# Re-timing of the batch loop: PSUM bank order in the seven-product blocks, the cross-partition maximum, and placement of the image-token attention steps in the last two trips

A Trainium2 kernel in Tile, reviewed for correctness before it was run.

## The reference

~~~python
import numpy as np
import jax
import jax.numpy as jnp
def _softmax(x, axis=-1):
    return jax.nn.softmax(x, axis=axis)
def _gelu(x):
    return jax.nn.gelu(x, approximate=True)
def _silu(x):
    return jax.nn.silu(x)
def _sigmoid(x):
    return jax.nn.sigmoid(x)
def _layernorm(x, axis=-1, eps=1e-05):
    m = jnp.mean(x, axis=axis, keepdims=True)
    v = jnp.var(x, axis=axis, keepdims=True)
    return (x - m) / jnp.sqrt(v + eps)
def _scatter_add(tgt, idx, src, axis=0):
    return tgt.at[idx].add(src)
def _segment_sum(src, seg, n):
    return jax.ops.segment_sum(src, seg, n)
kernel_name = 'mk_xattn_seq_d1_seqx_r2_59d396'
def setup_inputs(seed: int=0):
    np.random.seed(seed)
    _w = jnp.asarray
    def _rec_inputs():
        import jax
        import jax.numpy as jnp
        _rk = jax.random.key(seed)
        x = -0.0001548 + 1 * jax.random.normal(jax.random.fold_in(_rk, 1), (16, 100, 640), jnp.float32)
        _lenS = 100 - jax.random.randint(jax.random.fold_in(_rk, 7), (16,), 0, max(1, 100 // 4) + 1, jnp.int32)
        _lenS2 = 722 - jax.random.randint(jax.random.fold_in(_rk, 8), (16,), 0, max(1, 722 // 4) + 1, jnp.int32)
        _ctx_768P = jax.random.normal(jax.random.fold_in(_rk, 11), (16, 16, 384), jnp.float32)
        _ctx_768c = jax.random.dirichlet(jax.random.fold_in(_rk, 511), 0.3 * jnp.ones((16,), jnp.float32), (16, 722))
        _ctx_768t = jnp.einsum('bsk,bkd->bsd', _ctx_768c, _ctx_768P)
        _ctx_768t = _ctx_768t * jax.lax.rsqrt(jnp.mean(jnp.square(_ctx_768t)) + 1e-12) * 0.953939
        ctx_768 = 0.00141353 + 0.998943 * (_ctx_768t + 0.3 * jax.random.normal(jax.random.fold_in(_rk, 611), (16, 722, 384), jnp.float32))
        return (x, ctx_768)
    x, ctx_768 = _rec_inputs()
    def _L0_xattn_setup():
        import jax, jax.numpy as jnp
        import numpy as np
        HEADS = 8
        NUM_TOKENS = 4
        CROSS_ATTENTION_DIM = 384
        def _mha(q, k, v, heads=HEADS):
            B, Sq, H = q.shape
            Sk = k.shape[1]
            d = H // heads
            qh = q.reshape(B, Sq, heads, d).transpose(0, 2, 1, 3)
            kh = k.reshape(B, Sk, heads, d).transpose(0, 2, 1, 3)
            vh = v.reshape(B, Sk, heads, d).transpose(0, 2, 1, 3)
            scores = jnp.einsum('bhqd,bhkd->bhqk', qh, kh) * jnp.asarray(d, q.dtype) ** (-0.5)
            probs = jax.nn.softmax(scores, axis=-1)
            out = jnp.einsum('bhqk,bhkd->bhqd', probs, vh)
            return out.transpose(0, 2, 1, 3).reshape(B, Sq, H)
        key = jax.random.key(seed)
        ks = jax.random.split(key, 10)
        B, S, H, CAD, T = (4, 512, 640, CROSS_ATTENTION_DIM, NUM_TOKENS)
        sc = 0.02
        return {'hidden_states': jax.random.normal(ks[0], (B, S, H), jnp.float32), 'encoder_hidden_states': jax.random.normal(ks[1], (B, 77 + T, CAD), jnp.float32), 'Wq': jax.random.normal(ks[2], (H, H), jnp.float32) * sc, 'Wk': jax.random.normal(ks[3], (CAD, H), jnp.float32) * sc, 'Wv': jax.random.normal(ks[4], (CAD, H), jnp.float32) * sc, 'Wq_ca': jax.random.normal(ks[5], (T, H), jnp.float32) * sc, 'Wk_ca': jax.random.normal(ks[6], (CAD, H), jnp.float32) * sc, 'Wv_ca': jax.random.normal(ks[7], (CAD, H), jnp.float32) * sc, 'Wout': jax.random.normal(ks[8], (H, H), jnp.float32) * sc, 'b_out': jnp.zeros((H,), jnp.float32)}
    _L0_xattn_all = _L0_xattn_setup()
    _L0_xattn_in = {k: v for k, v in _L0_xattn_all.items() if k in ('Wq', 'Wk', 'Wv', 'Wq_ca', 'Wk_ca', 'Wv_ca', 'Wout', 'b_out')}
    del _L0_xattn_all
    return {'x': x, 'ctx_768': ctx_768, 'L0_xattn_Wq': _L0_xattn_in['Wq'], 'L0_xattn_Wk': _L0_xattn_in['Wk'], 'L0_xattn_Wv': _L0_xattn_in['Wv'], 'L0_xattn_Wq_ca': _L0_xattn_in['Wq_ca'], 'L0_xattn_Wk_ca': _L0_xattn_in['Wk_ca'], 'L0_xattn_Wv_ca': _L0_xattn_in['Wv_ca'], 'L0_xattn_Wout': _L0_xattn_in['Wout'], 'L0_xattn_b_out': _L0_xattn_in['b_out']}
def reference(x, ctx_768, L0_xattn_Wq, L0_xattn_Wk, L0_xattn_Wv, L0_xattn_Wq_ca, L0_xattn_Wk_ca, L0_xattn_Wv_ca, L0_xattn_Wout, L0_xattn_b_out):
    import jax
    import jax.numpy as jnp
    def _L0_xattn_ref(hidden_states, encoder_hidden_states, Wq, Wk, Wv, Wq_ca, Wk_ca, Wv_ca, Wout, b_out):
        import jax, jax.numpy as jnp
        import numpy as np
        HEADS = 8
        NUM_TOKENS = 4
        CROSS_ATTENTION_DIM = 384
        def _mha(q, k, v, heads=HEADS):
            B, Sq, H = q.shape
            Sk = k.shape[1]
            d = H // heads
            qh = q.reshape(B, Sq, heads, d).transpose(0, 2, 1, 3)
            kh = k.reshape(B, Sk, heads, d).transpose(0, 2, 1, 3)
            vh = v.reshape(B, Sk, heads, d).transpose(0, 2, 1, 3)
            scores = jnp.einsum('bhqd,bhkd->bhqk', qh, kh) * jnp.asarray(d, q.dtype) ** (-0.5)
            probs = jax.nn.softmax(scores, axis=-1)
            out = jnp.einsum('bhqk,bhkd->bhqd', probs, vh)
            return out.transpose(0, 2, 1, 3).reshape(B, Sq, H)
        residual = hidden_states
        unet_size = residual.shape[1]
        end_pos = encoder_hidden_states.shape[1] - NUM_TOKENS
        enc = encoder_hidden_states[:, :end_pos, :]
        ca = encoder_hidden_states[:, end_pos:, :]
        query = hidden_states @ Wq
        keyt = enc @ Wk
        valt = enc @ Wv
        hs = _mha(query, keyt, valt)
        ca_q1 = jnp.einsum('btc,th->bch', ca, Wq_ca)
        indices = np.linspace(0, CROSS_ATTENTION_DIM - 1, unet_size).astype(np.int64)
        ca_q1 = ca_q1[:, indices, :]
        ca_hs1 = _mha(ca_q1, residual, residual)
        ca_q2 = ca_hs1 @ Wq
        ca_k2 = ca @ Wk_ca
        ca_v2 = ca @ Wv_ca
        ca_hs2 = _mha(ca_q2, ca_k2, ca_v2)
        out = hs + ca_hs2
        out = out @ Wout + b_out
        out = out + residual
        return out
    x = _L0_xattn_ref(x, ctx_768, L0_xattn_Wq, L0_xattn_Wk, L0_xattn_Wv, L0_xattn_Wq_ca, L0_xattn_Wk_ca, L0_xattn_Wv_ca, L0_xattn_Wout, L0_xattn_b_out)
    return x
_drawn_inputs = setup_inputs
def setup_inputs(seed=0):
    import zlib
    import numpy as np
    out = dict(_drawn_inputs(seed))
    spreads = {'L0_xattn_b_out': (0.0, 0.1)}
    factors = {'L0_xattn_Wq': 8.0, 'L0_xattn_Wk': 8.0, 'L0_xattn_Wq_ca': 8.0, 'L0_xattn_Wk_ca': 8.0}
    for name, (base, spread) in spreads.items():
        noise = np.random.default_rng([zlib.crc32(name.encode()), seed]).standard_normal(out[name].shape)
        drawn = base * np.exp(spread * noise) if base else spread * noise
        out[name] = jnp.asarray(drawn.astype(out[name].dtype))
    for name, factor in factors.items():
        out[name] = (out[name] * factor).astype(out[name].dtype)
    return out
~~~

## The kernel before

This version passed the check below.

~~~python
from contextlib import ExitStack, nullcontext
import concourse.bass as bass
import concourse.tile as tile
from concourse import mybir
from concourse.masks import make_identity
from concourse._compat import with_exitstack
F32 = mybir.dt.float32
AF = mybir.ActivationFunctionType
ALU = mybir.AluOpType
AX = mybir.AxisListType
PSUM = bass.MemoryType.PSUM
B, S, H = 16, 100, 640
NH, D = 8, 80
CAD, T = 384, 4
SK = 722 - T
P = 128
HC = H // P
CC = CAD // P
KH = SK // 2
KC = [(u + k, P) for u in (0, KH) for k in (0, P)] + [(u + 2 * P, KH - 2 * P) for u in (0, KH)]
NP = len(KC) // 2
PAIR = [(0, 0), (1, 0), (0, 1), (1, 1), (2, 0), (2, 1)]
PC = [KC[PAIR.index((i, 0))] for i in range(NP)]
ROWS = NH * S
NB = ROWS // 32
OC = [(r, min(P, (B - 1) * S - r)) for r in range(0, (B - 1) * S, P)] + [((B - 1) * S, S)]
HT = NH * T
QC = [(0, 64), (64, S)]
QZ = [(0, 32), (32, 64), (64, 96), (96, S)]
SCALE = float(D) ** -0.5
LOW = -3.0e38
HEADS = [range(c * P // D, ((c + 1) * P - 1) // D + 1) for c in range(HC)]
NHC = max(len(r) for r in HEADS)
PIECES = []
for h in range(NH):
    lo = h * D
    while lo < (h + 1) * D:
        c = lo // P
        hi = min((h + 1) * D, (c + 1) * P)
        PIECES.append((h, c, lo - h * D, lo - c * P, hi - lo))
        lo = hi
GROUPS = [
    (0, [-1, 0, 1]),
    (2, [1, 2, 3, -1]),
    (4, [3, -1, 4]),
    (5, [-1, 4, 5, 6]),
    (8, [6, 7, -1]),
]
NG = 4
RG = 4
def packed(w, c):
    if c < 4:
        lo = (c // 2) * D + 32 * (c % 2)
        return w.rearrange("(r k) n -> r k n", r=RG)[:, lo : lo + 32]
    return w.rearrange("(h k) n -> h k n", h=NH)[:, 64:]
S1, S2, S4 = range(3)
T1, T2, T4 = range(3)
@with_exitstack
def kernel_body(
    ctx: ExitStack,
    tc: tile.TileContext,
    x: bass.AP,
    xt: bass.AP,
    enct: bass.AP,
    cat: bass.AP,
    cas: bass.AP,
    wq: bass.AP,
    wqt: bass.AP,
    wkt: bass.AP,
    wv: bass.AP,
    wqcat: bass.AP,
    wkca: bass.AP,
    wvca: bass.AP,
    wout: bass.AP,
    bout: bass.AP,
    out: bass.AP,
):
    nc = tc.nc
    const = ctx.enter_context(tc.tile_pool(name="const", bufs=1))
    inp = ctx.enter_context(tc.tile_pool(name="inp", bufs=2))
    qpool = ctx.enter_context(tc.tile_pool(name="qpool", bufs=1))
    main = ctx.enter_context(tc.tile_pool(name="main", bufs=1))
    small = ctx.enter_context(tc.tile_pool(name="small", bufs=1))
    dram = ctx.enter_context(
        tc.tile_pool(name="dram", bufs=1, space=bass.MemoryType.DRAM)
    )
    ps4 = ctx.enter_context(tc.tile_pool(name="ps4", bufs=4, space=PSUM))
    ps1 = ctx.enter_context(tc.tile_pool(name="ps1", bufs=4, space=PSUM))
    def psum4(name):
        return [
            ps4.tile([P, 512], F32, tag="ps4", name=f"{name}_{j}") for j in range(4)
        ]
    def psum1(name):
        return ps1.tile([P, 512], F32, tag="ps1", name=name)
    def wide(name):
        return main.tile([P, ROWS], F32, tag="wide", name=name, bufs=3)
    def scores_tile(name):
        return main.tile([P, 2, ROWS], F32, tag="st", name=name, bufs=NP)
    def hs_tile(name):
        return main.tile([P, H], F32, tag="hs", name=name)
    def hsT_tile(name):
        return main.tile([P, HC, P], F32, tag="hsT", name=name, bufs=2)
    def xn_tile(name):
        return main.tile([P, H], F32, tag="xn", name=name, bufs=3)
    def vb_tile(name):
        return main.tile([P, T, H], F32, tag="vb", name=name)
    def load_x(p):
        xT = inp.tile([P, 2, HC, S], F32, tag="xT", name=f"xT_{p}")
        nc.sync.dma_start(
            out=xT, in_=xt[2 * p : 2 * p + 2].rearrange("b p c s -> p b c s")
        )
        return xT
    def enc_tile(name):
        enc = inp.tile([P, CC * SK + 3 * KH], F32, tag="enc", name=name)
        return (
            enc[:, : CC * SK].rearrange("p (c k) -> p c k", c=CC),
            enc[:, CC * SK :].rearrange("p (j k) -> p j k", j=3),
        )
    def load_enc(b):
        enc = enc_tile(f"enc_{b}")
        nc.sync.dma_start(out=enc[0], in_=enct[b])
        return enc
    def in_order(dma):
        tc.keep_in_program_order(dma)
    wv_sb = const.tile([P, CC, H], F32, name="wv_sb")
    wq_sb = const.tile([P, HC, H], F32, name="wq_sb")
    wk_sb = const.tile([P, CC, H], F32, name="wk_sb")
    kT = const.tile([P, HC, SK], F32, name="kT")
    wout_sb = const.tile([P, HC, H], F32, name="wout_sb")
    bias = const.tile([P, H], F32, name="bias")
    wv2 = const.tile([P, 3, H // 2], F32, name="wv2")
    wk2 = const.tile([P, 3, 2, P], F32, name="wk2")
    wk4 = const.tile([P, P], F32, name="wk4")
    wvca_sb = enc_tile("wvca")[0][:, :, :H]
    enc = enc_tile("enc_0")
    for c in range(CC):
        in_order(nc.sync.dma_start(out=enc[0][:, c, :P], in_=enct[0][:, c, :P]))
        for cols in [slice(0, H // 2), slice(H // 2, H)] if c == 0 else [slice(0, H)]:
            nc.scalar.dma_start(
                out=wv_sb[:, c, cols], in_=wv[c * P : (c + 1) * P, cols]
            )
    for lo, hi in [(P, KH), (KH, SK)]:
        in_order(nc.sync.dma_start(out=enc[0][:, :, lo:hi], in_=enct[0][:, :, lo:hi]))
    tokens = vb_tile("tokens")
    cat_sb = tokens[:, CC, : CC * B * T].rearrange("p (c n) -> p c n", c=CC)
    wkca_sb = tokens[:, :CC, :]
    in_order(nc.sync.dma_start(out=cat_sb, in_=cat.rearrange("p c b t -> p c (b t)")))
    in_order(nc.sync.dma_start(out=wkca_sb, in_=wkca.rearrange("(c p) n -> p c n", p=P)))
    wqt_sb = wout_sb
    in_order(nc.sync.dma_start(out=wqt_sb, in_=wqt.rearrange("(c p) r -> p c r", p=P)))
    xT = inp.tile([P, 2, HC, S], F32, tag="xT", name="xT_0")
    in_order(nc.sync.dma_start(out=xT, in_=xt[0:2].rearrange("b p c s -> p b c s")))
    for c in range(HC):
        in_order(nc.sync.dma_start(out=kT[:, c, :CAD], in_=packed(wkt, c)))
    halves = [t[:, u] for t in [scores_tile(f"wq_{i}") for i in range(NP)] for u in range(2)]
    room = halves.pop()
    wq_in = [t[:, :H] for t in halves]
    for c in range(HC):
        in_order(nc.sync.dma_start(out=wq_in[c], in_=wq[c * P : (c + 1) * P]))
    in_order(nc.sync.dma_start(out=wvca_sb, in_=wvca.rearrange("(c p) n -> p c n", p=P)))
    vs = []
    for i in range(NP):
        v = const.tile([PC[i][1], 4, NH // 2, D + 1], F32, name=f"v_{i}")
        nc.gpsimd.memset(v[:, :, :, D : D + 1], 1.0)
        vs.append(v)
    def block(i, g):
        i, u = PAIR[i]
        return vs[i][:, 2 * u + g]
    m2 = const.tile([P, HC, NG, HT], F32, name="m2")
    nc.gpsimd.memset(m2, 0.0)
    for h, c, r, s, k in PIECES:
        nc.gpsimd.dma_start(
            out=m2[s : s + k, c, GROUPS[c][1].index(-1), h * T : (h + 1) * T],
            in_=wqcat[h * D + r : h * D + r + k, :],
        )
    hmask = const.tile([P, HC, NHC], F32, name="hmask")
    nc.gpsimd.memset(hmask, 1.0)
    for c in range(HC):
        first = c * P - HEADS[c][0] * D
        nc.gpsimd.affine_select(
            out=hmask[:, c], in_=hmask[:, c], compare_op=ALU.is_ge, fill=0.0,
            base=first, pattern=[[-D, NHC]], channel_multiplier=1,
        )
        nc.gpsimd.affine_select(
            out=hmask[:, c], in_=hmask[:, c], compare_op=ALU.is_ge, fill=0.0,
            base=D - 1 - first, pattern=[[D, NHC]], channel_multiplier=-1,
        )
    ident = const.tile([P, P], F32, name="ident")
    make_identity(nc, ident)
    qmask = const.tile([P, 2], F32, name="qmask")
    m = const.tile([P, HC, B, HT], F32, name="m")
    e1 = const.tile([P, ROWS], F32, name="e1")
    nc.gpsimd.memset(e1[96:, :], LOW)
    ys = []
    for j in range(2):
        y = const.tile([S, NH, HT + 1], F32, name=f"y_{j}")
        nc.gpsimd.memset(y[:, :, HT:], 1.0)
        ys.append(y)
    def first_values(i, enc, engines, halves=(0, 1)):
        k, n = KC[i]
        for g in halves:
            engine = engines[g]
            v_ps = psum1(f"v_ps_0_{i}_{g}")
            for c in range(CC):
                nc.tensor.matmul(
                    v_ps[:n, : H // 2],
                    enc[0][:, c, k : k + n],
                    wv_sb[:, c, g * (H // 2) : (g + 1) * (H // 2)],
                    start=(c == 0),
                    stop=(c == CC - 1),
                )
            engine(
                block(i, g)[:, :, :D],
                v_ps[:n, : H // 2].rearrange("p (h d) -> p h d", d=D),
            )
    class Blocks:
        def __init__(self, name, a, w, to, view, swap):
            self.name, self.a, self.w, self.to, self.view = name, a, w, to, view
            self.swap = swap
        def sum(self, j, *products, first=False, last=False):
            bank = self.banks[j]
            for i, (a, w) in enumerate(products):
                a, w = self.a[a], self.w[w]
                left, right = (w, a) if self.swap else (a, w)
                nc.tensor.matmul(
                    bank[: left.shape[1], : right.shape[1]],
                    left,
                    right,
                    start=(first and i == 0),
                    stop=(last and i == len(products) - 1),
                    skip_group_check=True,
                )
            return self.view(bank)
        def first_half(self, room=None):
            self.banks = (
                room or [psum1(f"{self.name}_ps_{j}") for j in range(4)]
            )
            c11, c12, c21, c22 = self.to
            m = self.sum(0, ("11", "11"), first=True)
            self.copies = [nc.scalar.copy(c22, m)]
            m = self.sum(3, ("S2", "T2"), first=True)
            nc.vector.tensor_tensor(c21, m, c22, ALU.add)
            m = self.sum(1, ("S1", "T1"), first=True)
            nc.vector.tensor_tensor(c22, m, c22, ALU.add)
            m = self.sum(2, ("S3", "T3"), first=True)
            nc.vector.tensor_tensor(c22, m, c22, ALU.add)
        def second_half(self):
            c11, c12, c21, c22 = self.to
            m = self.sum(0, ("12", "21"), ("31", "31"), last=True)
            self.copies.append(nc.scalar.copy(c11, m))
            m = self.sum(1, ("S4", "22"), ("31", "32"), last=True)
            nc.vector.tensor_tensor(c12, m, c21, ALU.add)
            m = self.sum(2, ("22", "T4"), ("32", "31"), last=True)
            nc.vector.tensor_tensor(c21, m, c21, ALU.add)
            m = self.sum(3, ("32", "32"), last=True)
            self.done = nc.vector.tensor_tensor(c22, m, c22, ALU.add)
    def sums(to, raw):
        (a11, a12), (a21, a22) = raw
        for out, left, right, op in (
            (to[S1], a21, a22, ALU.add),
            (to[S2], to[S1], a11, ALU.subtract),
            (a21, a11, a21, ALU.subtract),
            (to[S4], a12, to[S2], ALU.subtract),
        ):
            nc.gpsimd.tensor_tensor(out, left, right, op)
    def weight_sums(to, raw):
        (w11, w12), (w21, w22) = raw
        for out, left, right, op in (
            (to[T1], w12, w11, ALU.subtract),
            (to[T2], w22, to[T1], ALU.subtract),
            (w12, w22, w12, ALU.subtract),
            (to[T4], w21, to[T2], ALU.subtract),
        ):
            nc.gpsimd.tensor_tensor(out, left, right, op)
    def enc_sums(enc):
        raw, to = enc
        sums(
            [to[:, j] for j in range(3)],
            [[raw[:, c, u * KH : (u + 1) * KH] for c in range(2)] for u in range(2)],
        )
    def a_blocks(enc, k, n):
        raw, to = enc
        half = lambda c, u: raw[:, c, u * KH + k : u * KH + k + n]
        blocks = {j: to[:, i, k : k + n] for j, i in (("S1", S1), ("S2", S2), ("S4", S4))}
        blocks |= {"11": half(0, 0), "12": half(1, 0), "S3": half(0, 1), "22": half(1, 1)}
        return blocks | {"31": half(2, 0), "32": half(2, 1)}
    def w_blocks(raw, to):
        blocks = {"T1": to(T1), "T2": to(T2), "T3": raw(0, 1), "T4": to(T4)}
        return blocks | {
            f"{c + 1}{u + 1}": raw(c, u) for c in range(CC) for u in range(2)
        }
    wv_blocks = w_blocks(
        lambda c, u: wv_sb[:, c, u * (H // 2) : (u + 1) * (H // 2)],
        lambda j: wv2[:, j],
    )
    wk_blocks = [
        w_blocks(
            lambda c, u: wk_sb[:, c, (2 * i + u) * P : (2 * i + u + 1) * P],
            lambda j: wk2[:, j, i],
        )
        for i in range(2)
    ]
    def values(b, i, enc):
        k, n = PC[i]
        return Blocks(
            f"v_{b}_{i}",
            a_blocks(enc, k, n),
            wv_blocks,
            [vs[i][:, j, :, :D] for j in range(4)],
            lambda m: m[:n, : H // 2].rearrange("p (h d) -> p h d", d=D),
            False,
        )
    def queries_tiles(p):
        return [
            qpool.tile([P, n, 2, 2 * S], F32, tag=tag, name=f"{tag}_{p}")
            for tag, n in (("qp", 2), ("qz", 1))
        ]
    def queries(p, xT, tiles, n):
        qp, qz = tiles
        q_ps = psum1(f"q_ps_{p}_{n}")
        for c in range(HC):
            nc.tensor.matmul(
                q_ps[:, : 2 * S].rearrange("p (j s) -> p j s", j=2),
                wq_sb[:, c, n * P : (n + 1) * P],
                xT[:, :, c, :],
                start=(c == 0),
                stop=(c == HC - 1),
            )
        if n < 4:
            nc.scalar.copy(qp[:, n // 2, n % 2], q_ps[:, : 2 * S])
        else:
            for u in range(2):
                nc.scalar.mul(
                    qz[:, 0, :, u * S : (u + 1) * S],
                    q_ps[:, : 2 * S].rearrange("p (j s) -> p j s", j=2),
                    qmask[:, u : u + 1],
                )
    def keys1(b, n, products):
        copies = []
        for g in range(2):
            k_ps = psum1(f"kT_ps_{b}_{n}_{g}")
            for c, (w, a) in enumerate(products[g]):
                nc.tensor.matmul(
                    k_ps[:, :KH], w, a, start=(c == 0), stop=(c == CC - 1)
                )
            copies.append(nc.scalar.copy(kT[:, n, g * KH : (g + 1) * KH], k_ps[:, :KH]))
        return copies
    def first_keys(enc):
        for n in range(HC):
            keys1(
                0,
                n,
                [
                    [
                        (wk_sb[:, c, n * P : (n + 1) * P], enc[0][:, c, k : k + KH])
                        for c in range(CC)
                    ]
                    for k in (0, KH)
                ],
            )
    def last_keys(b, enc):
        a = a_blocks(enc, 0, KH)
        w1, w2, w3 = (wk_sb[:, c, 4 * P :] for c in range(CC))
        return keys1(
            b,
            4,
            [
                [(w1, a["11"]), (w2, a["12"]), (w3, a["31"])],
                [(w1, a["S1"]), (wk4, a["22"]), (w3, a["32"])],
            ],
        )
    def key_blocks(b, i, enc):
        return Blocks(
            f"k_{b}_{i}",
            a_blocks(enc, 0, KH),
            wk_blocks[i],
            [kT[:, 2 * i + u, k : k + KH] for k in (0, KH) for u in range(2)],
            lambda m: m[:, :KH],
            True,
        )
    def scores(b, g, tiles):
        qp, qz = tiles
        s_ps = psum4(f"s_ps_{b}_{g}")
        for a in range(2):
            k, n = KC[2 * g + a]
            for c in range(HC):
                for r in range(RG):
                    rows = slice(32 * r, 32 * r + 32)
                    if c < 4:
                        rhs = qp[rows, c // 2, c % 2, (b % 2) * S : (b % 2 + 1) * S]
                        lo, hi = (c // 2) * S, (c // 2 + 1) * S
                    else:
                        rhs, lo, hi = qz[rows, 0, b % 2], 0, 2 * S
                    nc.tensor.matmul(
                        s_ps[r][:n, 256 * a + lo : 256 * a + hi],
                        kT[rows, c, k : k + n],
                        rhs,
                        start=(a == 0 and c == 0),
                        stop=(c == HC - 1),
                        skip_group_check=True,
                    )
        st = scores_tile(f"st_{b}_{g}")[:n]
        for r in range(RG):
            copied = nc.scalar.copy(
                st[:, :, 2 * r * S : 2 * (r + 1) * S],
                s_ps[r][:n].rearrange("p (a q) -> p a q", a=2)[:, :, : 2 * S],
            )
        return st, copied
    def wait_for(ins, other):
        tc.add_manual_dep(
            ins.ins,
            other.ins.name,
            mybir.DependencyInfo(
                mybir.DependencyClass.Sync, mybir.DependencyReason.DATA
            ),
            reason="apart",
        )
    class Maximum:
        def __init__(self, top, name):
            self.name = name
            self.step = self.steps(top)
            self.over = None
        def go(self, n=8):
            for _ in zip(range(n), self.step):
                pass
        def steps(self, top):
            name = self.name
            turned = wide(f"turned_{name}").rearrange("p (b k) -> p b k", k=32)
            yield nc.vector.transpose(turned.rearrange("p b k -> p (b k)"), top)
            quad = small.tile([P, NB], F32, tag="quad", name=f"quad_{name}")
            yield nc.vector.tensor_reduce(quad, turned, AX.X, ALU.max)
            side = small.tile([32, 4, NB], F32, tag="side", name=f"side_{name}")
            for j in range(4):
                nc.vector.tensor_copy(side[:, j, :], quad[32 * j : 32 * j + 32, :])
            mx = small.tile([P, NB], F32, tag="mx", name=f"mx_{name}")
            nc.vector.tensor_reduce(
                mx[:32], side.rearrange("p q b -> p b q"), AX.X, ALU.max
            )
            for j in range(1, 4):
                nc.vector.tensor_copy(mx[32 * j : 32 * j + 32, :], mx[:32])
            yield
            spread = wide(f"spread_{name}").rearrange("p (b k) -> p b k", k=32)
            yield nc.vector.tensor_copy(spread, mx.unsqueeze(2).to_broadcast([P, NB, 32]))
            self.over = wide(f"over_{name}")
            yield nc.vector.transpose(self.over, spread.rearrange("p b k -> p (b k)"))
    def keys(b):
        for c, (_, groups) in enumerate(GROUPS):
            at = [i for i, h in enumerate(groups) if h >= 0]
            n, step = len(at), at[1] - at[0]
            nc.gpsimd.tensor_tensor(
                m2[:, c, at[0] : at[-1] + 1 : step, :],
                m[:, c, b, :].unsqueeze(1).to_broadcast([P, n, HT]),
                hmask[:, c, :n].unsqueeze(2).to_broadcast([P, n, HT]),
                ALU.mult,
            )
    class Second:
        def __init__(self, b, xT):
            self.b, self.xT = b, xT[:, b % 2]
            self.top = None
            self.ca = small.tile([S, T, S], F32, tag="ca", name=f"ca_{b}", bufs=2)
            nc.sync.dma_start(
                out=self.ca, in_=cas[b].unsqueeze(0).to_broadcast([S, T, S])
            )
        def products(self):
            b = self.b
            y_ps = psum1(f"y_ps_{b}")
            for c, (to, groups) in enumerate(GROUPS):
                n = len(groups)
                nc.tensor.matmul(
                    y_ps[:S, to * HT : (to + n) * HT],
                    self.xT[:, c, :],
                    m2[:, c, :n, :].rearrange("p h k -> p (h k)"),
                    start=(c == 0),
                    stop=(c == HC - 1),
                    skip_group_check=True,
                )
            self.g = g = small.tile([S, NH, T], F32, tag="g", name=f"g_{b}")
            summed = nc.vector.tensor_reduce(
                g.rearrange("p h t -> p (h t)"),
                y_ps[:S, : 15 * HT].rearrange("p (j u k) -> p u k j", u=5, k=HT)[:, 0],
                AX.X,
                ALU.add,
            )
            self.y_ps = y_ps
            return summed
        def copy(self):
            b, y_ps = self.b, self.y_ps
            self.y = ys[b % 2]
            nc.scalar.copy(
                self.y[:, :, :HT].rearrange("p (u h) k -> p u h k", u=2),
                y_ps[:S, HT : 11 * HT].rearrange("p (u h k) -> p u h k", u=2, h=5)[
                    :, :, :4, :
                ],
            )
        def scores1(self, behind=None):
            b, g = self.b, self.g
            e = e1[:S].rearrange("p (h s) -> p h s", h=NH)
            for t in range(T):
                to = e if t == 0 else product_tile(f"e1_{b}_{t}")[:S].rearrange(
                    "p (h s) -> p h s", h=NH
                )
                first = nc.gpsimd.tensor_tensor(
                    to,
                    self.ca[:, t, :].unsqueeze(1).to_broadcast([S, NH, S]),
                    g[:, :, t].unsqueeze(2).to_broadcast([S, NH, S]),
                    ALU.mult,
                )
                if t:
                    nc.gpsimd.tensor_tensor(e, e, to, ALU.add)
                elif behind:
                    wait_for(first, behind)
        def softmax1(self, n=8):
            if not self.top:
                self.top = Maximum(e1, f"1_{self.b}")
            self.top.go(n)
            if self.top.over is not None:
                nc.vector.tensor_tensor(e1[:S], e1[:S], self.top.over[:S], ALU.subtract)
        def exponentials1(self, behind):
            with tc.issue_after(behind.ins):
                nc.scalar.activation(e1[:S], e1[:S], AF.Exp, scale=SCALE)
        def softmax2(self):
            b = self.b
            z_ps = psum1(f"z_ps_{b}")
            for h in range(NH):
                for lo, hi in QZ:
                    nc.tensor.matmul(
                        z_ps[lo:hi, h * (HT + 1) : (h + 1) * (HT + 1)],
                        e1[:S, h * S + lo : h * S + hi],
                        self.y[:, h, :],
                        start=True,
                        stop=True,
                    )
            z_v = z_ps[:S, : NH * (HT + 1)].rearrange("p (h k) -> p h k", h=NH)
            rz = small.tile([S, NH], F32, tag="rz", name=f"rz_{b}")
            nc.vector.reciprocal(rz.unsqueeze(2), z_v[:, :, HT:])
            z = small.tile([S, NH, HT], F32, tag="z", name=f"z_{b}")
            nc.vector.tensor_tensor(
                z, z_v[:, :, :HT], rz.unsqueeze(2).to_broadcast([S, NH, HT]), ALU.mult
            )
            self.z = z
            self.vb = vb = vb_tile(f"vb_{b}")
            nc.gpsimd.dma_start(
                out=vb[:S],
                in_=va_d[b * T : (b + 1) * T, :].unsqueeze(0).to_broadcast([S, T, H]),
            )
        def scores2(self):
            b, z = self.b, self.z
            s2 = small.tile([S, NH, T], F32, tag="s2", name=f"s2_{b}")
            nc.vector.tensor_reduce(
                s2.rearrange("p h t -> p (h t)"),
                z.rearrange("p h k -> p k h"),
                AX.X,
                ALU.add,
            )
            mx = small.tile([S, NH], F32, tag="mx2", name=f"mx2_{b}")
            nc.vector.tensor_reduce(mx, s2, AX.X, ALU.max)
            e = small.tile([S, NH, T], F32, tag="e2", name=f"e2_{b}")
            nc.vector.tensor_tensor(
                e, s2, mx.unsqueeze(2).to_broadcast([S, NH, T]), ALU.subtract
            )
            nc.scalar.activation(e, e, AF.Exp, scale=SCALE)
            self.e = e
        def softmax3(self):
            b, e = self.b, self.e
            sm = small.tile([S, NH], F32, tag="sm2", name=f"sm2_{b}")
            nc.vector.tensor_reduce(sm, e, AX.X, ALU.add)
            nc.vector.reciprocal(sm, sm)
            p2 = small.tile([S, NH, T], F32, tag="p2", name=f"p2_{b}")
            nc.vector.tensor_tensor(
                p2, e, sm.unsqueeze(2).to_broadcast([S, NH, T]), ALU.mult
            )
            self.p2 = p2
        def values2(self, behind=None):
            b, p2, vb = self.b, self.p2, self.vb
            self.hs2 = main.tile([S, H], F32, tag="hs2", name=f"hs2_{b}")
            sums = self.hs2.rearrange("p (h d) -> p h d", h=NH)
            for t in range(T):
                to = sums if t == 0 else product_tile(f"hs2_{b}_{t}")[:S, :H].rearrange(
                    "p (h d) -> p h d", h=NH
                )
                first = nc.gpsimd.tensor_tensor(
                    to,
                    vb[:S, t, :].rearrange("p (h d) -> p h d", h=NH),
                    p2[:, :, t].unsqueeze(2).to_broadcast([S, NH, D]),
                    ALU.mult,
                )
                if t:
                    nc.gpsimd.tensor_tensor(sums, sums, to, ALU.add)
                elif behind:
                    wait_for(first, behind)
    def product_tile(name):
        return main.tile([P, ROWS], F32, tag="product", name=name)
    hsTs = {}
    class Last:
        def __init__(self, b):
            self.b = b
            self.split = b == B - 1
            self.t_ps = None
        def load(self):
            self.xn = {}
            for r, (lo, n) in enumerate(OC):
                if not self.b * S < lo + n <= (self.b + 1) * S:
                    continue
                xn = self.xn[r] = xn_tile(f"xn_{r}")
                nc.sync.dma_start(
                    out=xn[:n], in_=x.rearrange("b s n -> (b s) n")[lo : lo + n]
                )
                nc.gpsimd.tensor_tensor(xn[:n], xn[:n], bias[:n], ALU.add)
        def transpose(self, chunks=[(0, HC)]):
            b, hs = self.b, self.hs
            if not self.t_ps:
                self.t_ps = psum1(f"hst_ps_{b}")
            t_v = self.t_ps[:, : HC * S].rearrange("p (c s) -> p c s", c=HC)
            for c0, c1 in chunks:
                for c in range(c0, c1):
                    nc.tensor.transpose(
                        t_v[:, c], hs[:S, c * P : (c + 1) * P], ident[:S, :S]
                    )
                for r, (lo, n) in enumerate(OC):
                    first, end = max(lo, b * S), min(lo + n, (b + 1) * S)
                    if first >= end:
                        continue
                    if r not in hsTs:
                        hsTs[r] = hsT_tile(f"hsT_{r}")
                    nc.scalar.copy(
                        hsTs[r][:, c0:c1, first - lo : end - lo],
                        t_v[:, c0:c1, first - b * S : end - b * S],
                    )
        def project(self):
            for r, xn in self.xn.items():
                lo, n = OC[r]
                o_ps = [psum1(f"o_ps_{r}_{k}") for k in range(2)]
                order = [(c, k) for k in range(2) for c in range(HC)]
                if self.split:
                    order.sort(key=lambda ck: (ck[0] >= 2, ck[1]))
                for c, k in order:
                    nc.tensor.matmul(
                        o_ps[k][:n, : H // 2],
                        hsTs[r][:, c, :n],
                        wout_sb[:, c, k * (H // 2) : (k + 1) * (H // 2)],
                        start=(c == 0),
                        stop=(c == HC - 1),
                    )
                o_v = out.rearrange("b s n -> (b s) n")[lo : lo + n]
                for k in range(2):
                    cols = slice(k * (H // 2), (k + 1) * (H // 2))
                    nc.vector.tensor_tensor(
                        xn[:n, cols], o_ps[k][:n, : H // 2], xn[:n, cols], ALU.add
                    )
                    if self.split:
                        nc.sync.dma_start(out=o_v[:, cols], in_=xn[:n, cols])
                if not self.split:
                    nc.sync.dma_start(out=o_v, in_=xn[:n])
    act, dve = nc.scalar.copy, nc.vector.tensor_copy
    idle = small.tile([P, P], F32, tag="idle", name="idle")
    nc.vector.memset(idle, 0.0)
    idle_ps = psum1("idle_ps")
    for _ in range(5):
        nc.tensor.matmul(idle_ps[:, :P], idle, idle, start=True, stop=True)
    for i in (0, 1, 4, 2):
        first_values(i, enc, (act, dve))
    k2_ps = psum1("k2_ps")
    for n in range(HC):
        for c in range(CC):
            for lo in (0, 64):
                nc.tensor.matmul(
                    k2_ps[lo : lo + 64, n * B * T : (n + 1) * B * T],
                    wkca_sb[:, c, n * P + lo : n * P + lo + 64],
                    cat_sb[:, c, :],
                    start=(c == 0),
                    stop=(c == CC - 1),
                )
    k2T, at = [], 0
    for n, heads in enumerate(HEADS):
        cols = len(heads) * B * T
        k2T.append(room[:, at : at + cols])
        at += cols
        nc.vector.tensor_tensor(
            k2T[n].rearrange("p (h k) -> p h k", h=len(heads)),
            k2_ps[:, n * B * T : (n + 1) * B * T]
            .unsqueeze(1)
            .to_broadcast([P, len(heads), B * T]),
            hmask[:, n, : len(heads)].unsqueeze(2).to_broadcast([P, len(heads), B * T]),
            ALU.mult,
        )
    for c in range(HC):
        m_ps = psum1(f"m_ps_{c}")
        for n, heads in enumerate(HEADS):
            nc.tensor.matmul(
                m_ps[:, heads[0] * B * T : (heads[-1] + 1) * B * T],
                wqt_sb[:, n, c * P : (c + 1) * P],
                k2T[n],
                start=(n == 0),
                stop=(n == HC - 1),
                skip_group_check=True,
            )
        copied = nc.vector.tensor_copy(
            m[:, c].rearrange("p b (h t) -> p h b t", h=NH),
            m_ps.rearrange("p (h b t) -> p h b t", h=NH, b=B),
        )
    second = Second(0, xT)
    keys(0)
    for c in range(HC):
        w_ps = psum1(f"w_ps_{c}")
        for cc in range(CC):
            nc.tensor.transpose(
                w_ps[:, cc * P : (cc + 1) * P], kT[:, c, cc * P : (cc + 1) * P], ident
            )
        (dve if c % 2 else act)(
            wk_sb[:, :, c * P : (c + 1) * P],
            w_ps[:, : CC * P].rearrange("p (a n) -> p a n", a=CC),
        )
    summed = second.products()
    second.copy()
    second.scores1()
    keys(1)
    with tc.issue_after(summed.ins):
        for c in range(HC):
            for u in range(2):
                nc.vector.tensor_copy(
                    wq_sb[:, c, 2 * u * P : 2 * (u + 1) * P].rearrange(
                        "p (a r k) -> p a r k", a=2, r=RG
                    ),
                    wq_in[c].rearrange("p (r k) -> p r k", r=RG)[:, :, u * D : u * D + 64]
                    .rearrange("p r (a k) -> p a r k", a=2),
                )
            nc.vector.tensor_copy(
                wq_sb[:, c, 4 * P :].rearrange("p (h k) -> p h k", h=NH),
                wq_in[c].rearrange("p (h k) -> p h k", h=NH)[:, :, 64:],
            )
    first_keys(enc)
    va = wide("va")[:, : H // 2]
    va_ps = psum1("va_ps")
    for c in range(CC):
        for n in range(2):
            nc.tensor.matmul(
                va_ps[n * B * T : (n + 1) * B * T, : H // 2],
                cat_sb[:, c, :],
                wvca_sb[:, c, n * (H // 2) : (n + 1) * (H // 2)],
                start=(c == 0),
                stop=(c == CC - 1),
            )
    nc.scalar.copy(va, va_ps[:, : H // 2])
    va_d = dram.tile([B * T, H], F32, name="va_d")
    for n in range(2):
        nc.scalar.dma_start(
            out=va_d[:, n * (H // 2) : (n + 1) * (H // 2)],
            in_=va[n * B * T : (n + 1) * B * T],
        )
    with tc.issue_after(copied.ins):
        nc.vector.tensor_reduce(
            qmask, ident.rearrange("p (r u k) -> p u r k", r=RG, u=2), AX.XY, ALU.add
        )
    tiles = queries_tiles(0)
    for n in range(HC):
        queries(0, xT, tiles, n)
    nc.gpsimd.dma_start(out=bias, in_=bout[0].partition_broadcast(P))
    last = None
    engines = {mybir.EngineType.Pool, mybir.EngineType.PE, mybir.EngineType.DVE}
    ctx.enter_context(tc.manual_schedule(engines=engines))
    for b in range(B):
        p = b // 2
        e_in, now = enc, second
        if b % 2 == 0 and b + 2 < B:
            xT_next = load_x(p + 1)
        if b + 1 < B:
            enc = load_enc(b + 1)
            second = Second(b + 1, xT_next if b % 2 else xT)
        if b == 0:
            nc.sync.dma_start(out=wout_sb, in_=wout.rearrange("(c p) n -> p c n", p=P))
        mine = Last(b)
        st = []
        def subtract(*pairs):
            for i in pairs:
                n = KC[2 * i][1]
                less = nc.vector.tensor_tensor(
                    st[i],
                    st[i],
                    top.over[:n].unsqueeze(1).to_broadcast([n, 2, ROWS]),
                    ALU.subtract,
                )
            return less
        def larger(i):
            n = KC[2 * i][1]
            for u in range(2):
                nc.vector.tensor_tensor(most[:n], most[:n], st[i][:, u], ALU.max)
        if b == 0:
            now.softmax1()
        pair, copied = scores(b, 0, tiles)
        st.append(pair)
        most = wide(f"most_{b}")
        top = Maximum(most, f"{b}")
        nc.vector.tensor_tensor(most, st[0][:, 0], st[0][:, 1], ALU.max)
        if b + 1 < B:
            enc_sums(enc)
        if last:
            last.load()
        if b == B - 1:
            mine.load()
        if b:
            va, vb, vc = (values(b, i, e_in) for i in range(NP))
            va.first_half()
        else:
            weight_sums(
                [wk2[:, j] for j in range(3)],
                [
                    [
                        wk_sb[:, c, : 4 * P].rearrange("p (i u n) -> p u i n", i=2, u=2)[:, u]
                        for u in range(2)
                    ]
                    for c in range(2)
                ],
            )
            nc.gpsimd.tensor_tensor(
                wk4, wk_sb[:, 1, 4 * P :], wk_sb[:, 0, 4 * P :], ALU.subtract
            )
            first_values(3, e_in, (act, act))
            now.exponentials1(copied)
        pair, copied = scores(b, 1, tiles)
        st.append(pair)
        larger(1)
        if b:
            va.second_half()
        else:
            first_values(5, e_in, (act, act), [0])
        if b in (0, B - 1):
            now.softmax2()
            now.scores2()
            now.softmax3()
            now.values2()
        pair, copied = scores(b, 2, tiles)
        st.append(pair)
        if 0 < b < B - 1:
            now.softmax1(3)
        if last:
            last.transpose()
        larger(2)
        if b == 0:
            first_values(5, e_in, (act, act), [1])
        elif b < B - 1:
            vb.first_half()
            now.softmax1()
            room = psum4(f"room_{b}")
            vc.first_half(room)
            top.go(2)
            vb.second_half()
            now.exponentials1(vb.copies[1])
            top.go()
            vc.second_half()
        else:
            top.go()
            last.project()
            room = psum4(f"room_{b}")
            vb.first_half(room)
            subtract(0)
            vc.first_half()
            vb.second_half()
            subtract(1)
            vc.second_half()
            subtract(2)
        if b + 1 < B:
            ka, kb = (key_blocks(b + 1, i, enc) for i in range(2))
            room = psum4(f"room1_{b}")
            if b:
                subtract(0)
                if last:
                    last.project()
                second.products()
                now.softmax2()
                ka.first_half(room)
                with tc.issue_after(ka.copies[0].ins):
                    second.copy()
                now.scores2()
                subtract(1)
                now.softmax3()
                kb.first_half()
                less = subtract(2)
                ka.second_half()
            else:
                second.products()
                ka.first_half(room)
                second.copy()
                kb.first_half()
                top.go()
                ka.second_half()
                subtract(0, 1, 2)
            kb.second_half()
            copies = ka.copies[1:] + kb.copies[1:] + last_keys(b + 1, enc)
        else:
            copies = []
        for i, e in enumerate(st):
            after = copies[(0, 1, 1)[i]] if copies else None
            with tc.issue_after(after.ins) if after else nullcontext():
                nc.scalar.activation(e, e, AF.Exp, scale=SCALE)
        if b == B - 2:
            second.scores1()
            now.values2(less)
            second.softmax1()
            second.exponentials1(copies[-1])
        elif 0 < b < B - 1:
            now.values2(less)
            second.scores1()
        elif b == 0:
            second.scores1()
            weight_sums(
                [wv2[:, j] for j in range(3)],
                [
                    [wv_sb[:, c, u * (H // 2) : (u + 1) * (H // 2)] for u in range(2)]
                    for c in range(2)
                ],
            )
        if b + 2 < B:
            keys(b + 2)
        if b % 2 and b + 1 < B:
            xT, tiles = xT_next, queries_tiles(p + 1)
            for n in range(HC):
                queries(p + 1, xT, tiles, n)
        mine.hs = hs = hs_tile(f"hs_{b}")
        hs2 = now.hs2
        for g in range(2):
            a_ps = psum1(f"a_ps_{b}_{g}")
            a_v = a_ps[:S, : 4 * (D + 1)].rearrange("p (h e) -> p h e", e=D + 1)
            for h in range(4 * g, 4 * g + 4):
                if b == B - 1 and h == NH - 1:
                    mine.transpose([(0, 2)])
                for i in range(len(KC)):
                    for lo, hi in QC:
                        nc.tensor.matmul(
                            a_v[lo:hi, h % 4],
                            st[i // 2][:, i % 2, h * S + lo : h * S + hi],
                            block(i, h // 4)[:, h % 4],
                            start=(i == 0),
                            stop=(i == len(KC) - 1),
                        )
            rs = small.tile([S, 4], F32, tag="rs", name=f"rs_{b}_{g}")
            nc.vector.reciprocal(rs.unsqueeze(2), a_v[:, :, D : D + 1])
            cols = slice(4 * g * D, 4 * (g + 1) * D)
            nc.vector.tensor_tensor(
                hs[:S, cols].rearrange("p (h d) -> p h d", h=4),
                a_v[:, :, :D],
                rs.unsqueeze(2).to_broadcast([S, 4, D]),
                ALU.mult,
            )
            added = nc.vector.tensor_tensor(
                hs[:S, cols], hs[:S, cols], hs2[:, cols], ALU.add
            )
        last = mine
    last.transpose([(2, HC)])
    last.project()
def kernel(
    x,
    ctx_768,
    L0_xattn_Wq,
    L0_xattn_Wk,
    L0_xattn_Wv,
    L0_xattn_Wq_ca,
    L0_xattn_Wk_ca,
    L0_xattn_Wv_ca,
    L0_xattn_Wout,
    L0_xattn_b_out,
):
    import numpy as np
    import concourse.bacc as bacc
    from concourse.bass_utils import run_bass_kernel_spmd
    x, ctx = np.asarray(x), np.asarray(ctx_768)
    enc, ca = ctx[:, :SK], ctx[:, SK:]
    picked = np.linspace(0, CAD - 1, S).astype(np.int64)
    arrays = {
        "x": x,
        "xt": x.reshape(B, S, HC, P).transpose(0, 3, 2, 1),
        "enct": enc.reshape(B, SK, CC, P).transpose(0, 3, 2, 1),
        "cat": ca.reshape(B, T, CC, P).transpose(3, 2, 0, 1),
        "cas": ca[:, :, picked],
        "wq": np.asarray(L0_xattn_Wq),
        "wqt": np.asarray(L0_xattn_Wq).T,
        "wkt": np.asarray(L0_xattn_Wk).T,
        "wv": np.asarray(L0_xattn_Wv),
        "wqcat": np.asarray(L0_xattn_Wq_ca).T,
        "wkca": np.asarray(L0_xattn_Wk_ca),
        "wvca": np.asarray(L0_xattn_Wv_ca),
        "wout": np.asarray(L0_xattn_Wout),
        "bout": np.asarray(L0_xattn_b_out).reshape(1, H),
    }
    arrays = {f"in_{n}": np.ascontiguousarray(a) for n, a in arrays.items()}
    nc = bacc.Bacc("TRN2", target_bir_lowering=False, num_devices=1)
    args = [
        nc.dram_tensor(n, a.shape, mybir.dt.from_np(a.dtype), kind="ExternalInput").ap()
        for n, a in arrays.items()
    ]
    args.append(nc.dram_tensor("out_0", (B, S, H), F32, kind="ExternalOutput").ap())
    with tile.TileContext(nc) as tc:
        kernel_body(tc, *args)
    r = run_bass_kernel_spmd(nc, [arrays], core_ids=[0])
    return r.results[0]["out_0"]
~~~

## The change

The change shortens stalls in the batch loop. In `first_half` the block products now touch their four banks in the order in which they are listed, and the small cross-partition moves in `Maximum` become reductions, so that VectorE does not take the port pair it shares with GpSimd. The second attention's steps are spread between the value products, and the last two batches start `products`, `softmax2` and `values2` earlier so that the tail has less serial work. On trip 0 the exponentials are queued behind the final key copy.

~~~diff
--- before.py
+++ after.py
@@ -237,24 +237,24 @@
             )
             c11, c12, c21, c22 = self.to
             m = self.sum(0, ("11", "11"), first=True)
             self.copies = [nc.scalar.copy(c22, m)]
-            m = self.sum(3, ("S2", "T2"), first=True)
+            m = self.sum(1, ("S2", "T2"), first=True)
             nc.vector.tensor_tensor(c21, m, c22, ALU.add)
-            m = self.sum(1, ("S1", "T1"), first=True)
+            m = self.sum(2, ("S1", "T1"), first=True)
             nc.vector.tensor_tensor(c22, m, c22, ALU.add)
-            m = self.sum(2, ("S3", "T3"), first=True)
+            m = self.sum(3, ("S3", "T3"), first=True)
             nc.vector.tensor_tensor(c22, m, c22, ALU.add)
         def second_half(self):
             c11, c12, c21, c22 = self.to
             m = self.sum(0, ("12", "21"), ("31", "31"), last=True)
             self.copies.append(nc.scalar.copy(c11, m))
-            m = self.sum(1, ("S4", "22"), ("31", "32"), last=True)
+            m = self.sum(2, ("S4", "22"), ("31", "32"), last=True)
             nc.vector.tensor_tensor(c12, m, c21, ALU.add)
-            m = self.sum(2, ("22", "T4"), ("32", "31"), last=True)
+            m = self.sum(3, ("22", "T4"), ("32", "31"), last=True)
             nc.vector.tensor_tensor(c21, m, c21, ALU.add)
-            m = self.sum(3, ("32", "32"), last=True)
-            self.done = nc.vector.tensor_tensor(c22, m, c22, ALU.add)
+            m = self.sum(1, ("32", "32"), last=True)
+            nc.vector.tensor_tensor(c22, m, c22, ALU.add)
     def sums(to, raw):
         (a11, a12), (a21, a22) = raw
         for out, left, right, op in (
             (to[S1], a21, a22, ALU.add),
@@ -430,15 +430,19 @@
             quad = small.tile([P, NB], F32, tag="quad", name=f"quad_{name}")
             yield nc.vector.tensor_reduce(quad, turned, AX.X, ALU.max)
             side = small.tile([32, 4, NB], F32, tag="side", name=f"side_{name}")
             for j in range(4):
-                nc.vector.tensor_copy(side[:, j, :], quad[32 * j : 32 * j + 32, :])
+                nc.vector.tensor_reduce(
+                    side[:, j, :], quad[32 * j : 32 * j + 32, :].unsqueeze(2), AX.X, ALU.max
+                )
             mx = small.tile([P, NB], F32, tag="mx", name=f"mx_{name}")
-            nc.vector.tensor_reduce(
-                mx[:32], side.rearrange("p q b -> p b q"), AX.X, ALU.max
-            )
-            for j in range(1, 4):
-                nc.vector.tensor_copy(mx[32 * j : 32 * j + 32, :], mx[:32])
+            for j in range(4):
+                nc.vector.tensor_reduce(
+                    mx[32 * j : 32 * j + 32, :],
+                    side.rearrange("p q b -> p b q"),
+                    AX.X,
+                    ALU.max,
+                )
             yield
             spread = wide(f"spread_{name}").rearrange("p (b k) -> p b k", k=32)
             yield nc.vector.tensor_copy(spread, mx.unsqueeze(2).to_broadcast([P, NB, 32]))
             self.over = wide(f"over_{name}")
@@ -787,8 +791,10 @@
         if b == 0:
             now.softmax1()
         pair, copied = scores(b, 0, tiles)
         st.append(pair)
+        if b == B - 1:
+            now.softmax2()
         most = wide(f"most_{b}")
         top = Maximum(most, f"{b}")
         nc.vector.tensor_tensor(most, st[0][:, 0], st[0][:, 1], ALU.max)
         if b + 1 < B:
@@ -815,58 +821,68 @@
                 wk4, wk_sb[:, 1, 4 * P :], wk_sb[:, 0, 4 * P :], ALU.subtract
             )
             first_values(3, e_in, (act, act))
             now.exponentials1(copied)
+        if b == B - 1:
+            now.scores2()
+            now.softmax3()
+            now.values2()
         pair, copied = scores(b, 1, tiles)
         st.append(pair)
         larger(1)
         if b:
             va.second_half()
         else:
             first_values(5, e_in, (act, act), [0])
-        if b in (0, B - 1):
+        if b == 0:
             now.softmax2()
             now.scores2()
             now.softmax3()
             now.values2()
         pair, copied = scores(b, 2, tiles)
         st.append(pair)
         if 0 < b < B - 1:
-            now.softmax1(3)
+            now.softmax1(2)
         if last:
             last.transpose()
         larger(2)
+        if b == B - 2:
+            second.products()
         if b == 0:
             first_values(5, e_in, (act, act), [1])
         elif b < B - 1:
             vb.first_half()
-            now.softmax1()
+            now.softmax1(2)
             room = psum4(f"room_{b}")
             vc.first_half(room)
+            now.softmax1()
             top.go(2)
             vb.second_half()
             now.exponentials1(vb.copies[1])
+            top.go(1)
+            vc.second_half()
             top.go()
+        else:
+            vb.first_half()
+            room = psum4(f"room_{b}")
+            top.go(1)
+            vc.first_half(room)
+            top.go(1)
+            vb.second_half()
+            top.go()
+            subtract(0)
             vc.second_half()
-        else:
-            top.go()
+            subtract(1, 2)
             last.project()
-            room = psum4(f"room_{b}")
-            vb.first_half(room)
-            subtract(0)
-            vc.first_half()
-            vb.second_half()
-            subtract(1)
-            vc.second_half()
-            subtract(2)
         if b + 1 < B:
             ka, kb = (key_blocks(b + 1, i, enc) for i in range(2))
             room = psum4(f"room1_{b}")
             if b:
                 subtract(0)
                 if last:
                     last.project()
-                second.products()
+                if b < B - 2:
+                    second.products()
                 now.softmax2()
                 ka.first_half(room)
                 with tc.issue_after(ka.copies[0].ins):
                     second.copy()
@@ -888,9 +904,9 @@
             copies = ka.copies[1:] + kb.copies[1:] + last_keys(b + 1, enc)
         else:
             copies = []
         for i, e in enumerate(st):
-            after = copies[(0, 1, 1)[i]] if copies else None
+            after = copies[(0, 1, 1)[i] if b else 3] if copies else None
             with tc.issue_after(after.ins) if after else nullcontext():
                 nc.scalar.activation(e, e, AF.Exp, scale=SCALE)
         if b == B - 2:
             second.scores1()
~~~

## The check

The check is the build for the chip, then a run in the instruction-level simulator with its race detector on. The run must end, and the outputs must be finite and agree with the reference within bounds. The ways it can end:

A. it passes
B. a data race: two accesses to the same memory (SBUF, PSUM or DRAM) that nothing orders, a PSUM bank conflict among them
C. a semaphore race: a wait that different increments can meet, or an increment or clear that is not ordered with a wait and can change what the wait sees
D. deadlock or hang: instructions wait on each other for ever, whether the build finds the cycle, the simulator stops, or the run times out
E. NaN or inf turns up in an output or on the way
F. wrong values: finite, but they differ from the reference by more than the check allows
G. a read of memory that was never written or still holds another tile's data, or an access out of bounds
H. the build refuses the kernel: no space, an operand or instruction that the hardware rules do not allow, or a check of the builder such as low-precision accumulation
I. the chip stops the program with an error

## The review, before the run

**Least trusted place: `second.products()` under `if b == B - 2`, directly before `vb.first_half()`.** It lengthens the life of `y_ps`, so the slots must be counted.

`ps1` has `bufs=4` under one tag. `ps4` takes the other four of the eight PSUM banks. `products` takes one `ps1` slot for `y_ps`. Its readers are the VectorE reduce `summed` and the ScalarE copy in `second.copy()`, and the slot is free only after both.

On trip b = 14, `second.copy()` still stands where it was: after `ka.first_half(room)`, inside `with tc.issue_after(ka.copies[0].ins)`. That copy therefore cannot be issued before `ka.copies[0]`, which reads the first `ka` bank.

Between the two, PE runs in program order, because PE is in the `manual_schedule` engines:
- `products` writes `y_ps`, which holds slot 1 of 4.
- `vb.first_half()` has no `room`, so it names four `psum1` tiles. Sums 0, 1 and 2 take slots 2, 3 and 4.
- `self.sum(3, ("S3", "T3"), first=True)` needs a fifth slot.

The `vb` banks come free only in `vb.second_half()`, which is later in PE order. `y_ps` comes free only after `second.copy()`. That copy waits for `ka.copies[0]`, which needs a PE product behind the blocked one. The cycle is: `vb` bank 3, `y_ps` release, `second.copy`, `ka.copies[0]`, PE `ka` sum 0, `vb` bank 3. Nothing outside the cycle frees a slot.

The earlier placement was safe. `ka.first_half(room)` uses `ps4`, so `ka.copies[0]` and the copy of `y_ps` could run before `kb.first_half()` asked for four `ps1` slots. For b from 1 to 13 that order is kept by `if b < B - 2`. Trip 0 is also as before.

**Bank renumbering in `Blocks`: safe.** S2T2 goes to bank 1 and is finished there by `("32", "32")`. S1T1 goes to bank 2 with S4·22 and 31·32. S3T3 goes to bank 3 with 22·T4 and 32·31. Each group still starts and ends in one bank, and the additions into c12, c21 and c22 read the same sums. `self.done` had no reader.

**`Maximum`: safe.** `quad[...].unsqueeze(2)` is [32, 25, 1] and reduces over a length of one, which is a copy. `mx` gets the same four-way maximum in each quadrant. The Trainium skill's SBUF page says `tensor_reduce` has no 2-port mode on trn2, which fits the aim. A refusal of the unit axis is possible but unlikely.

**Generator counts: safe.** There are five steps. `softmax1(2)`, `softmax1(2)`, `softmax1()` consume 2, 2 and 1. `over` is set only in the fifth step, so the subtraction runs once. `top.go(2)`, `go(1)`, `go()` on middle trips and `go(1)`, `go(1)`, `go()` on the last trip both finish before `subtract(0)`.

**`wide`, 3 slots: safe.** `most`, `turned_1` and `spread_1` fill it. `over_1` reuses `turned_1` after the quad reduce, and the next `turned` follows the release of `spread_1`.

**Last trip: safe.** `z_ps` is released by VectorE operations that precede `va`'s evacuations. `vc.first_half(room)` now uses `ps4`, and `last.project()` follows all the block halves.

**`copies[3]` on trip 0: safe.** The list has 1 + 1 + 2 = 4 entries.

**m2 for trip 14: safe.** `keys(15)` is issued on trip 13, after `products` for batch 14, so the earlier `products` reads the right data.

Races, NaN and wrong values have no new path, since Tile orders all the tiles concerned. The slot cycle should be reported when the kernel is built.

A 3%, B 1%, C 0.5%, D 92%, E 0.5%, F 1%, G 0.5%, H 1%, I 0.5%.

Forecast: D.

## The result

The version deadlocked.

~~~text
DeadlockException: Deadlock detected!
Tile v_14_1_ps_3_8518 (needed by I-8525, InstMatmult from kernel.py::225) is waiting for a slot of tag 'ps1' of pool 'ps1' (bufs=4); all of that tag's slots are held by v_14_1_ps_0_8515, v_14_1_ps_1_8516, v_14_1_ps_2_8517, y_ps_15_8507.
If the tiles on a line above must be live at the same time, raise bufs= for their tag or give some of them another tag.
  line 1007, in kernel: with tile.TileContext(nc) as tc:
~~~

## The repair

A later version passed the same check. Against the failing version:

~~~diff
--- before.py
+++ after.py
@@ -847,6 +847,7 @@
         larger(2)
         if b == B - 2:
             second.products()
+            second.copy()
         if b == 0:
             first_values(5, e_in, (act, act), [1])
         elif b < B - 1:
@@ -884,8 +885,9 @@
                     second.products()
                 now.softmax2()
                 ka.first_half(room)
-                with tc.issue_after(ka.copies[0].ins):
-                    second.copy()
+                if b < B - 2:
+                    with tc.issue_after(ka.copies[0].ins):
+                        second.copy()
                 now.scores2()
                 subtract(1)
                 now.softmax3()
~~~

## Which parts matter

Each of these was run through the same check:

- only the part of the repair at lines 850 to 850 (from `if b == 0:`) of the failing version: deadlocked, as before

## Why

**The lines.** On trip b = 14 (`B - 2`) the change moves `second.products()` up to stand directly before `vb.first_half()`. It leaves `second.copy()` in its old place, after `ka.first_half(room)` and inside `with tc.issue_after(ka.copies[0].ins)`. There `second` is `Second(15)` and `vb` is `values(14, 1, ...)`. These are the tool's `y_ps_15` and `v_14_1`.

**Slots.** Pool `ps1` has four slots under one tag.

- `products` takes one slot for `y_ps`. Its readers are the VectorE reduction `summed` and the ScalarE copy in `second.copy()`, and the slot is free only after both.
- `vb.first_half()` is called without `room`, so it needs four tiles from the same tag. Sums 0, 1 and 2 take the remaining three slots.
- The matmul of `self.sum(3, ("S3", "T3"), first=True)` then needs a fifth slot. This is the waiter `v_14_1_ps_3` in the message, and the four holders listed are the three `vb` banks and `y_ps_15`.

**Why nothing is released.** In code order:

1. `products` first writes `y_ps_15`.
2. `vb.first_half()` takes three banks and stops at the fourth.
3. `vb.second_half()` uses those three banks for the last time.
4. `ka.first_half(room)` runs and contains `ka.copies[0]`.
5. `second.copy()` runs.

PE is among the `manual_schedule` engines, so its matmuls keep this order. The stopped matmul of step 2 holds back the PE work of steps 3 and 4. The three `vb` banks wait for step 3. The release of `y_ps_15` waits for step 5, which `issue_after` puts behind `ka.copies[0]`. That copy reads a `ka` product which PE cannot reach. ScalarE is not among the manually scheduled engines, so the `issue_after` edge is the constraint in the code that ties the copy behind the `ka` product.

In the version before, `products` came ahead of `now.softmax2()` and `ka.first_half(room)`, and the banks of the latter come from `ps4`. The copy could therefore finish before `kb.first_half()` asked for four `ps1` tiles.

**The repair.** It has two parts, and the version with both passed.

- The first adds `second.copy()` right after `second.products()` on trip 14. That copy depends on the products already issued and on no `ka` work.
- The second puts the late `second.copy()` under `if b < B - 2`, so that trip 14 has no reader of `y_ps_15` behind `ka.copies[0]`.

The first part alone was run and deadlocked as before. The late copy remained a reader of `y_ps_15`, so the release still waited for step 5. The second part alone was not run. By reading, it would remove the late reader, but `copy()` would never run for batch 15, so `self.y`, which `softmax2` reads, would not be set.

This is a cure and does not merely silence the check. The same values are copied once into the same `y`, and the release of the slot no longer waits for PE work behind the fourth `vb` bank.

The bank renumbering in `Blocks`, the reductions in `Maximum`, the generator counts, the last-trip reordering and `copies[3]` on trip 0 have no part in the fault. The repaired version keeps them and passes.

**Not settled.** No run shows whether dropping only the `issue_after` edge on trip 14, or giving `vb` a `ps4` room there, would also do. Raising `bufs`, as the message offers, looks closed. Each tile is [P, 512] in fp32, which is one 2 KiB bank. The two pools already take four banks each, and the Trainium skill's PSUM page gives eight per partition. This too was not run.

## On a chip

The exception comes on leaving `with tile.TileContext(nc) as tc:`, so no program is built and nothing reaches a chip. The objection is not a checker's nicety: the code's own order and the four slots of `ps1` make the waits unsatisfiable, and the Trainium skill's page on debugging hangs names an unsatisfiable set of waits as a cause of a hang. This rests on the code, the tool message and those pages; no chip run is shown.

## The review in hindsight

The review was right in letter and in place. The deciding step was to follow `y_ps` to its last reader instead of stopping at the moved `products` call: "That copy therefore cannot be issued before `ka.copies[0]`". It then counted `vb.first_half()` as four `psum1` tiles on top of `y_ps`, five against `bufs=4`. Its predicted waiter, the matmul of sum 3, and its four holders are exactly those in the message.

It also compared the old placement, where `ka` drew on `ps4`, and so explained why trips 1 to 13 stay sound. The areas it closed as safe are kept in the version that passes.

## What to carry to other kernels

When the writer of a pooled tile is moved earlier, find its last reader and every ordering edge on that reader, then count the slots of the tag that are requested between the two. A reader that `issue_after` puts behind an instruction which needs later work of an in-order engine keeps the slot until that engine gets there. Adding an early reader does not help while the late one remains: here the early copy alone still deadlocked, and the build passed with the late copy also skipped on that trip.
